# A change to a kernel

A Trainium2 kernel in Tile. Each change is traced through the code before it is run; then its result is given, and at the end why.

## The inputs

From the reference program:

~~~python
kernel_name = 'mk_cond_resid_d4_seqx_r4_20ee24'
~~~

The reference program's inputs, by name, type and shape:

~~~text
x: float32 [4, 512, 512]
cond_2048: float32 [4, 512]
L0_cond_W_emb: float32 [512, 1024]
L0_cond_b_emb: float32 [1024]
L0_cond_g_norm: float32 [512]
L0_cond_W_qkv: float32 [512, 1536]
L0_cond_g_q: float32 [32]
L0_cond_g_k: float32 [32]
L0_cond_W_out: float32 [512, 512]
L1_cond_W_ih: float32 [512, 1536]
L1_cond_W_hh: float32 [512, 1536]
L1_cond_b_ih: float32 [1536]
L1_cond_b_hh: float32 [1536]
L3_cond_b: float32 [512]
~~~

## The kernel

This version passes the check below.

~~~python
from contextlib import ExitStack
import concourse.bass as bass
import concourse.tile as tile
from concourse import mybir
from concourse.masks import make_identity
F16 = mybir.dt.float16
F32 = mybir.dt.float32
I32 = mybir.dt.int32
AF = mybir.ActivationFunctionType
ALU = mybir.AluOpType
AX = mybir.AxisListType
ENG = mybir.EngineType
B, T, D, H = 4, 512, 512, 16
P = 128
NB = T // 32
EPS = 1e-6
WS = 256.0
IWS = 1.0 / WS
KS_SCALE = 32.0
PE_SLOT = 1280
class Task:
    def __init__(self, name, deps=(), chunks=(), stages=(), acq=(), rel=(), settle=0, stage_lag=None, after=(), prio=0):
        self.name, self.deps, self.chunks, self.stages = name, list(deps), list(chunks), list(stages)
        self.acq, self.rel, self.settle = list(acq), list(rel), settle
        self.after = list(after)
        self.prio = prio
        self.ci = 0
        self.si = 0
        self.started = False
        self.pe_step = None
        self.next_stage = None
        self.done = None
        self.stage_lag = stage_lag or [1] * len(self.stages)
class Queue:
    def __init__(self, caps):
        self.free = dict(caps)
        self.pending = []
        self.step = 0
    def add(self, tasks):
        self.pending = sorted(self.pending + list(tasks), key=lambda t: t.prio)
    def _ready(self, t):
        return (all(d.done is not None and d.done <= self.step for d in t.deps)
                and all(d.started for d in t.after))
    def _start(self, t):
        if t.started:
            return True
        if not self._ready(t):
            return False
        need = {}
        for tag in t.acq:
            need[tag] = need.get(tag, 0) + 1
        if any(self.free[tag] < n for tag, n in need.items()):
            return False
        for tag in t.acq:
            self.free[tag] -= 1
        t.started = True
        return True
    def _finish_chunks(self, t):
        t.pe_step = self.step
        t.next_stage = self.step + (t.stage_lag[0] if t.stages else 0)
        if not t.stages:
            self._complete(t)
    def _complete(self, t):
        t.done = self.step + t.settle
        for tag in t.rel:
            self.free[tag] += 1
    def head(self, budget):
        left = dict(budget)
        for t in self.pending:
            if t.done is not None:
                continue
            if not t.chunks and not t.started and self._start(t):
                t.pe_step = self.step
                t.next_stage = self.step
                if not t.stages:
                    self._complete(t)
                    continue
            if t.started and t.ci >= len(t.chunks) and t.si < len(t.stages) and t.next_stage <= self.step:
                ops = t.stages[t.si]
                cost = {}
                for e, c, _ in ops:
                    cost[e] = cost.get(e, 0) + c
                if all(left.get(e, 1e9) >= c or left.get(e) == budget.get(e) for e, c in cost.items()):
                    for e, c, fn in ops:
                        if e in left:
                            left[e] -= c
                        fn()
                    t.si += 1
                    if t.si == len(t.stages):
                        self._complete(t)
                    else:
                        t.next_stage = self.step + t.stage_lag[t.si]
        self.pending = [t for t in self.pending if t.done is None]
    def pe(self, budget):
        left = budget
        for t in self.pending:
            if t.done is not None or t.ci >= len(t.chunks):
                continue
            if not self._start(t):
                continue
            while t.ci < len(t.chunks) and t.chunks[t.ci][0] <= left:
                c, fn = t.chunks[t.ci]
                fn()
                left -= c
                t.ci += 1
            if t.ci == len(t.chunks):
                self._finish_chunks(t)
        self.pending = [t for t in self.pending if t.done is None]
        return budget - left
    def flush(self, until):
        n = 0
        while not all(t.done is not None and t.done <= self.step for t in until):
            self.head({})
            self.pe(1e9)
            self.step += 1
            n += 1
            assert n < 10000, [t.name for t in until if t.done is None]
def body(ctx, tc, x, cond, W_emb, b_emb, g_norm, W_qkv, g_q, g_k, W_out, W_ih, W_hh, b_ih, b_hh, L3_b, out):
    nc = tc.nc
    PS = bass.MemoryType.PSUM
    cst = ctx.enter_context(tc.tile_pool(name="cst", bufs=1))
    drm = ctx.enter_context(tc.tile_pool(name="drm", bufs=1, space=bass.MemoryType.DRAM))
    pg = ctx.enter_context(tc.tile_pool(name="pg", bufs=1, space=PS))
    pb = ctx.enter_context(tc.tile_pool(name="pb", bufs=1, space=PS))
    X = pg.tile([P, 256], F32, name="X")
    Y = pg.tile([P, 128], F32, name="Y")
    def pm(name):
        return pb.tile([P, 512], F32, name=name, tag="m", bufs=2)
    ident = cst.tile([P, P], F32, name="ident")
    make_identity(nc, ident)
    bones = cst.tile([P, 4], F32, name="bones")
    nc.vector.tensor_reduce(bones, ident.rearrange("p (q s) -> p q s", q=4), AX.X, ALU.add)
    brow = cst.tile([P, 1], F32, name="brow")
    nc.vector.tensor_reduce(brow, ident.rearrange("p (q s) -> p q s", q=4)[:, :, 4:8], AX.XY, ALU.add)
    rows = cst.tile([34, P], F32, name="rows")
    VT = cst.tile([P, 34], F32, name="VT")
    gnT, beT, l3T = VT[:, 0:4], VT[:, 4:12], VT[:, 12:16]
    condT = VT[:, 16:32].rearrange("p (b j) -> p j b", j=4)
    gkk = cst.tile([P, 1], F32, name="gkk")
    def load_rows():
        nc.sync.dma_start(rows[16:32, :], cond.rearrange("b (j p) -> (b j) p", p=P))
        nc.sync.dma_start(rows[0:4, :], g_norm.rearrange("(j p) -> j p", p=P))
        nc.sync.dma_start(rows[4:12, :], b_emb.rearrange("(j p) -> j p", p=P))
        nc.sync.dma_start(rows[12:16, :], L3_b.rearrange("(j p) -> j p", p=P))
        for n, g in ((32, g_q), (33, g_k)):
            nc.sync.dma_start(rows[n:n + 1, :].rearrange("o (q s) -> o q s", q=4),
                              g.unsqueeze(0).unsqueeze(0).to_broadcast([1, 4, 32]))
        pvt = pm("pvt")
        nc.tensor.transpose(pvt[:, 0:34], rows, ident[0:34, 0:34])
        nc.vector.tensor_copy(VT, pvt[:, 0:34])
        nc.vector.tensor_tensor(gkk, VT[:, 32:33], VT[:, 33:34], ALU.mult)
        nc.vector.tensor_scalar(gkk, gkk, float(32.0 ** -0.5) * KS_SCALE, 1.0, ALU.mult, ALU.mult)
    AC = cst.tile([P, 4, 4], F32, name="AC")
    SC = cst.tile([P, 4, 4], F32, name="SC")
    RS = cst.tile([P, NB], F32, name="RS")
    Whi = cst.tile([P, 4, 4, 3, P], F16, name="Whi")
    Wlo = cst.tile([P, 4, 4, 3, P], F16, name="Wlo")
    V = cst.tile([P, 16, D], F32, name="V")
    bias = cst.tile([P, 3, 4, P], F32, name="bias")
    bhn = cst.tile([P, P], F32, name="bhn")
    zz = cst.tile([P, 512], F16, name="zz")
    ZT = [cst.tile([P, 2, 16, 4], F32, name=f"ZT{i}") for i in range(2)]
    D0 = [cst.tile([P, 16, 2], F32, name=f"D0{i}") for i in range(2)]
    CC = [cst.tile([P, 4, 4, 4], F16, name=f"CC{i}") for i in range(2)]
    for i in range(2):
        nc.gpsimd.memset(ZT[i], 1.0)
        nc.gpsimd.memset(ZT[i][:, :, :, 0:1], 0.0)
        nc.gpsimd.memset(D0[i], 0.0)
        nc.gpsimd.memset(CC[i], 0.0)
    nc.gpsimd.memset(zz, 0.0)
    for qq in range(4):
        nc.tensor.matmul(X[32 * qq:32 * qq + 32, :], zz[:, 0:32], zz[:, 0:256], start=True, stop=True, skip_group_check=True)
        nc.tensor.matmul(Y[32 * qq:32 * qq + 32, :], zz[:, 0:32], zz[:, 0:128], start=True, stop=True, skip_group_check=True)
    KD = drm.tile([2, 4, P, B, T], F16, name="KD")
    WD = {n: drm.tile([P, 2, 4, D], F16, name=f"WD{n}") for n in ("o", "q", "r", "z", "n")}
    GD = [drm.tile([4, B, 32, 3, P], F32, name=f"GD{i}") for i in range(NB)]
    def rsqrt(dst, v, n, pool, e):
        y = pool.tile([P, n], F32, name="nw_y", tag=f"nwy{n}", bufs=2)
        nc.vector.tensor_scalar(y.bitcast(I32), v.bitcast(I32), 1, None, ALU.logical_shift_right)
        nc.vector.tensor_scalar(y.bitcast(I32), y.bitcast(I32), -1.0, float(0x5F3759DF), ALU.mult, ALU.add)
        vh = pool.tile([P, n], F32, name="nw_v", tag=f"nwv{n}", bufs=2)
        e.tensor_scalar(vh, v, -0.5, 1.0, ALU.mult, ALU.mult)
        for it in range(3):
            t = pool.tile([P, n], F32, name="nw_t", tag=f"nwt{n}", bufs=2)
            e.tensor_tensor(t, y, y, ALU.mult)
            t2 = pool.tile([P, n], F32, name="nw_u", tag=f"nwu{n}", bufs=2)
            e.tensor_tensor(t2, t, vh, ALU.mult)
            o = dst if it == 2 else pool.tile([P, n], F32, name="nw_y", tag=f"nwy{n}", bufs=2)
            if e is nc.vector:
                e.scalar_tensor_tensor(o, t2, 1.5, y, ALU.add, ALU.mult)
            else:
                t3 = pool.tile([P, n], F32, name="nw_w", tag=f"nww{n}", bufs=2)
                e.tensor_scalar(t3, t2, 1.0, 1.5, ALU.mult, ALU.add)
                e.tensor_tensor(o, t3, y, ALU.mult)
            y = o
    EARLY = ("xT", "QS", "qh", "ql", "sq", "rv", "rq", "mx", "nb", "ls", "rqs", "nrq")
    ear = ctx.enter_context(tc.tile_pool(name="ear", bufs=1))
    def at(name, shape, dt=F32, bufs=1, tag=None):
        return (ear if name in EARLY else att).tile(shape, dt, name=name, tag=tag or name, bufs=bufs)
    def x_rows(i):
        return x[:, 32 * i:32 * i + 32, :]
    def load_x(i):
        xb = at("xb", [P, D])
        nc.sync.dma_start(xb, x_rows(i))
        return xb
    def transpose4(dst, src):
        for j in range(4):
            nc.tensor.transpose(dst[:, 128 * j:128 * j + 128], src[:, 128 * j:128 * j + 128], ident)
    def ab(t):
        return t.rearrange("p j b -> p (j b)").unsqueeze(2).to_broadcast([P, 16, 32])
    def lt(name, shape, dt=F32, bufs=1, tag=None):
        return lat.tile(shape, dt, name=name, tag=tag or name, bufs=bufs)
    KSC, WSC = {}, {}
    def load_ks(c):
        ks = lt("KS", [96, 2, B, T], F16, bufs=3)
        for part, src in ((0, 0), (1, 1), (2, 0)):
            nc.sync.dma_start(ks[32 * part:32 * part + 32],
                              KD[src, c // 2, 64 * (c % 2):64 * (c % 2) + 64].rearrange("(q d) b t -> d q b t", q=2))
        return ks
    def load_w(n):
        w = lt("WT", [P, 2, 4, D], F16, bufs=3)
        nc.sync.dma_start(w, WD[n])
        return w
    X1 = {}
    last = dict(S=[], TP=[], R=[])
    q_ = Queue(dict(m=2, s=3, O=1, P=4, PT=5, xb=1, xT=2, xn=1, QS=2, q=1, KS=3, WT=3, o=1, gi=1, x1=3, L=2))
    def block_tasks(i, first=False):
        tl = []
        s = {}
        def add(*a, pr, **k):
            t = Task(*a, prio=100 * i + pr, **k)
            tl.append(t)
            return t
        def ldx():
            s["xb"] = load_x(i)
        def mky():
            s["y"] = at("y", [P, D])
            nc.gpsimd.tensor_scalar(s["y"], s["xb"], RS[:, i:i + 1], 1.0, ALU.mult, ALU.mult)
        pre_tasks = []
        if not first:
            LX = add(f"LX{i}", pr=-72, acq=["xb", "xT"], stages=[[("DMA", 0, ldx)], [("Pool", 670, mky)]], stage_lag=[0, 2], settle=1)
        def t1a():
            s["px"] = pm("px")
            transpose4(s["px"], s["xb"])
        def t1b():
            s["py"] = pm("pyb")
            transpose4(s["py"], s["y"])
        def t1s0():
            s["xT"] = at("xT", [P, D], bufs=2)
            nc.scalar.activation(s["xT"], s["px"], AF.Copy)
        def t1s1():
            s["xn"] = at("xn", [P, D])
            nc.vector.tensor_tensor(s["xn"].rearrange("p (a t) -> p a t", t=32),
                                    s["py"].rearrange("p (a t) -> p a t", t=32), ab(AC), ALU.mult)
        def t1s2():
            xm = s["xn"]
            nc.gpsimd.tensor_tensor(xm.rearrange("p (a t) -> p a t", t=32),
                                    s["xn"].rearrange("p (a t) -> p a t", t=32), ab(SC), ALU.add)
            s["xh"] = at("xh", [P, 4, P], F16)
            s["xl"] = at("xl", [P, 4, P], F16)
            xf = s["xh"].rearrange("p j t -> p (j t)")
            nc.gpsimd.tensor_scalar(xf, xm, 1.0, 1.0, ALU.mult, ALU.mult)
            nc.gpsimd.tensor_tensor(s["xl"].rearrange("p j t -> p (j t)"), xm, xf, ALU.subtract)
        if not first:
            T1 = add(f"T1{i}", pr=-70, deps=[LX], acq=["m", "xn"], chunks=[(440, t1a)],
                     stages=[[("ACT", 480, t1s0)]], rel=["m"])
            T2 = add(f"T2{i}", pr=-69, deps=[T1], acq=["m"], chunks=[(440, t1b)],
                     stages=[[("DVE", 600, t1s1), ("Pool", 3200, t1s2)]], rel=["m", "xb"], settle=2)
        def ldw(n):
            def f():
                s["w" + n] = load_w(n)
            return f
        if not first:
            LQ = add(f"LQ{i}", pr=-68, acq=["WT"], deps=last["R"], stages=[[("DMA", 0, ldw("q"))]], settle=2)
        MMS = [(a, w, k) for a, w in ((0, 0), (1, 0), (0, 1)) for k in range(4)]
        def qch(j, part):
            def f():
                if j == 0 and part == 0:
                    s["pq"] = pm("pq")
                for n in range(4 * part, 4 * part + 4):
                        a, wi, k = MMS[n]
                        xa = s[("xh", "xl")[a]][:, k]
                        o = s["pq"][:, 128 * j:128 * j + 128]
                        if first:
                            xa, o = xa[:, :, 0:32], o.rearrange("p (b t) -> p b t", b=4)
                        nc.tensor.matmul(o, s["wq"][:, wi, k, 128 * j:128 * j + 128], xa, start=(n == 0), stop=(n == 11))
            return f
        def qs0():
            s["qh"] = at("qh", [P, 4, P], F16)
            s["sq"] = at("sq", [P, 4, P])
            f4 = s["pq"].rearrange("p (j t) -> p j t", j=4)
            nc.scalar.activation(s["qh"], f4, AF.Copy, scale=IWS)
            nc.scalar.activation(s["sq"], f4, AF.Square, scale=IWS)
        def qs1():
            s["ql"] = at("ql", [P, 4, P], F16)
            f4 = s["pq"].rearrange("p (j t) -> p j t", j=4)
            nc.vector.scalar_tensor_tensor(s["ql"], f4, IWS, s["qh"], ALU.mult, ALU.subtract)
        def qs2():
            s["QS"] = at("QS", [96, 4, 4, P], F16, bufs=2)
            for part, src in ((0, "qh"), (1, "qh"), (2, "ql")):
                for q in range(4):
                    nc.sync.dma_start(s["QS"][32 * part:32 * part + 32, :, q, :], s[src][32 * q:32 * q + 32])
        if not first:
            Q = add(f"Q{i}", pr=-67, deps=[T2, LQ], acq=["m", "q", "QS"], chunks=[(225, qch(j, u)) for j in range(4) for u in range(3)],
                    stages=[[("ACT", 960, qs0), ("DVE", 600, qs1), ("DMA", 0, qs2)]], rel=["m", "WT", "xn"])
        def rch():
            s["pr"] = pm("pr")
            for j in range(4):
                nc.tensor.matmul(s["pr"][:, 4 * j:4 * j + 4], s["sq"][:, j, :], bones, start=True, stop=True)
        def rs0():
            v = at("rv", [P, 16])
            nc.vector.tensor_scalar(v, s["pr"][:, 0:16], 1.0 / 32, EPS, ALU.mult, ALU.add)
            rq = at("rq", [P, 16])
            s["mx"] = at("mx", [P, 16], bufs=2)
            s["nb"] = at("nb", [P, 16], bufs=2)
            s["ls"] = at("ls", [P, 16], bufs=2)
            rsqrt(rq, v, 16, ear, nc.gpsimd)
            s["rqs"] = at("rqs", [P, 16], bufs=2)
            nc.gpsimd.tensor_scalar(s["rqs"], rq, 1.0 / KS_SCALE, 1.0, ALU.mult, ALU.mult)
            s["nrq"] = at("nrq", [P, 16], bufs=2)
            nc.gpsimd.tensor_scalar(s["nrq"], rq, -1.0 / KS_SCALE, 1.0, ALU.mult, ALU.mult)
        if first:
            R = Task("R0")
            R.started, R.done = True, 0
            for tag in ("xT", "QS", "L"):
                q_.free[tag] -= 1
        else:
            R = add(f"R{i}", pr=-66, deps=[Q], acq=["m", "L"], chunks=[(250, rch)], stages=[[("DVE", 240, rs0)]], rel=["m", "q"], settle=1)
        last["R"] = [R]
        s["ks"], s["PX"], s["PT"] = {}, {}, {}
        def ldk(j):
            def f():
                s["ks"][j] = load_ks(j)
            return f
        LK = {}
        STask = {}
        TPs = {}
        AVs = {}
        prev_av = None
        def sch(j, q):
            def f():
                t = pb.tile([P, 512], F32, name="ps", tag="s", bufs=3)
                s[("s", j, q)] = t
                for b in range(B):
                    nc.tensor.matmul(t[32 * b:32 * b + 32, :], s["QS"][:, j, q, 32 * b:32 * b + 32],
                                     s["ks"][2 * j + q // 2][:, q % 2, b, :], start=True, stop=True, skip_group_check=True)
            return f
        def smax(j, q):
            def f():
                h = 4 * j + q
                nc.vector.tensor_reduce(s["mx"][:, h:h + 1], s[("s", j, q)], AX.X, ALU.max)
                nc.vector.tensor_tensor(s["nb"][:, h:h + 1], s["mx"][:, h:h + 1], s["nrq"][:, h:h + 1], ALU.mult)
            return f
        def sexp(j, q):
            def f():
                h = 4 * j + q
                pe_ = at("PX", [P, D], bufs=4)
                s["PX"][h] = pe_
                nc.scalar.activation(pe_, s[("s", j, q)], AF.Exp, bias=s["nb"][:, h:h + 1], scale=s["rqs"][:, h:h + 1],
                                     accum_out=s["ls"][:, h:h + 1])
            return f
        def tpch(h):
            def f():
                s[("pt", h)] = pm("ptp")
                transpose4(s[("pt", h)], s["PX"][h])
            return f
        def tps(h):
            def f():
                s["PT"][h] = at("PT", [P, 4, P], bufs=5)
                nc.scalar.activation(s["PT"][h].rearrange("p k t -> p (k t)"), s[("pt", h)], AF.Copy)
            return f
        def avch(h, half):
            def f():
                if h == 0 and half == 0:
                    s["po"] = pb.tile([P, 512], F32, name="po", tag="O", bufs=1)
                for kt in (2 * half, 2 * half + 1):
                    for b in range(B):
                        nc.tensor.matmul(s["po"][32 * b:32 * b + 32, 32 * h:32 * h + 32],
                                         s["PT"][h][:, kt, 32 * b:32 * b + 32], V[:, 4 * b + kt, 32 * h:32 * h + 32],
                                         start=(kt == 0), stop=(kt == 3), skip_group_check=True)
            return f
        for j in range(4):
            for q in range(4):
                h = 4 * j + q
                if q % 2 == 0:
                    lk = add(f"LK{i}.{h}", pr=20 + 2 * h, acq=["KS"], stages=[[("DMA", 0, ldk(h // 2))]], settle=3)
                STask[h] = add(f"S{i}.{h}", pr=20 + 2 * h, deps=[R, lk], acq=["s", "P"], after=last["S"], chunks=[(280, sch(j, q))],
                               stages=[[("DVE", 730, smax(j, q))], [("ACT", 720, sexp(j, q))]],
                               rel=["s"] + (["KS"] if q % 2 == 1 else []))
                last["S"] = [STask[h]]
                TPs[h] = add(f"TP{i}.{h}", pr=20 + 2 * h, deps=[STask[h]], after=last["TP"], acq=["m", "PT"], chunks=[(440, tpch(h))],
                             stages=[[("ACT", 490, tps(h))]], rel=["m", "P"])
                last["TP"] = [TPs[h]]
                dep = [TPs[h]] + ([prev_av] if prev_av else [])
                AVs[h] = add(f"AV{i}.{h}", pr=20 + 2 * h, deps=dep, chunks=[(228, avch(h, 0)), (228, avch(h, 1))],
                             acq=["O"] if h == 0 else [], rel=["PT"])
                prev_av = AVs[h]
        def on():
            rl = at("rl", [P, 16])
            nc.vector.reciprocal(rl, s["ls"])
            s["o"] = at("o", [P, D])
            nc.vector.tensor_tensor(s["o"].rearrange("p (h d) -> p h d", h=16), s["po"].rearrange("p (h d) -> p h d", h=16),
                                    rl.unsqueeze(2).to_broadcast([P, 16, 32]), ALU.mult)
        ON = add(f"ON{i}", pr=60, deps=[AVs[15]], acq=["o"], stages=[[("DVE", 800, on)]], stage_lag=[1], rel=["O", "QS", "L"])
        def toch():
            s["pto"] = pm("pto")
            transpose4(s["pto"], s["o"])
        def tos():
            s["oT"] = at("oT", [P, D])
            nc.scalar.activation(s["oT"], s["pto"], AF.Copy)
            s["oh"] = at("oh", [P, 4, P], F16)
            s["ol"] = at("ol", [P, 4, P], F16)
            of = s["oh"].rearrange("p j t -> p (j t)")
            nc.gpsimd.tensor_scalar(of, s["oT"], 1.0, 1.0, ALU.mult, ALU.mult)
            nc.gpsimd.tensor_tensor(s["ol"].rearrange("p j t -> p (j t)"), s["oT"], of, ALU.subtract)
        TO = add(f"TO{i}", pr=61, deps=[ON], acq=["m"], chunks=[(440, toch)], stages=[[("ACT", 480, tos)]], rel=["m"], settle=1)
        LO = add(f"LO{i}", pr=62, acq=["WT"], deps=[AVs[8]], stages=[[("DMA", 0, ldw("o"))]], settle=2)
        def woch(j, part):
            def f():
                if j == 0 and part == 0:
                    s["pw"] = pm("pw")
                for n in range(4 * part, 4 * part + 4):
                        a, wi, k = MMS[n]
                        xa = ("oh", "ol")[a]
                        nc.tensor.matmul(s["pw"][:, 128 * j:128 * j + 128], s["wo"][:, wi, k, 128 * j:128 * j + 128],
                                         s[xa][:, k, :], start=(n == 0), stop=(n == 11))
            return f
        def wos():
            xa = s["oT"]
            nc.vector.scalar_tensor_tensor(xa, s["pw"], IWS, s["oT"], ALU.mult, ALU.add)
            X1[i] = lt("x1", [P, D], bufs=3)
            nc.gpsimd.tensor_tensor(X1[i], xa, s["xT"], ALU.add)
            s["x1h"] = at("x1h", [P, 4, P], F16)
            s["x1l"] = at("x1l", [P, 4, P], F16)
            xf = s["x1h"].rearrange("p j t -> p (j t)")
            nc.gpsimd.tensor_scalar(xf, X1[i], 1.0, 1.0, ALU.mult, ALU.mult)
            nc.gpsimd.tensor_tensor(s["x1l"].rearrange("p j t -> p (j t)"), X1[i], xf, ALU.subtract)
        WO = add(f"WO{i}", pr=63, deps=[TO, LO], acq=["m", "x1"], chunks=[(225, woch(j, u)) for j in range(4) for u in range(3)],
                 stages=[[("DVE", 600, wos)]], rel=["m", "WT", "xT", "o"], settle=2)
        gis = []
        for g, n in enumerate("rzn"):
            LG = add(f"LG{i}{n}", pr=64, acq=["WT"], deps=[AVs[12]] + (gis[-1:] if g > 1 else []),
                     stages=[[("DMA", 0, ldw(n))]], settle=2)
            def gch(g, n, part):
                def f():
                    if part == 0:
                        s["pgi" + n] = pm("pgi")
                    a, wi, k = MMS[part]
                    nc.tensor.matmul(s["pgi" + n], s[("x1h", "x1l")[a]][:, k, :], s["w" + n][:, wi, k, :],
                                     start=(part == 0), stop=(part == 11))
                return f
            def gst(g, n):
                def f():
                    gs = at("gs", [P, 4, P])
                    nc.vector.tensor_tensor(gs.rearrange("p q c -> p (q c)"), s["pgi" + n],
                                            bias[:, g].rearrange("p q c -> p (q c)"), ALU.add)
                    nc.sync.dma_start(GD[i][:, :, :, g, :].rearrange("q b t c -> (b t) q c"), gs)
                return f
            gis.append(add(f"GI{i}{n}", pr=64, deps=[WO, LG], acq=["m", "gi"], chunks=[(217, gch(g, n, p)) for p in range(12)],
                           stages=[[("DVE", 600, gst(g, n))]], rel=["m", "WT", "gi"], settle=1))
        if not first:
            return tl
        def xt(xb):
            def f():
                s["xb"] = xb
                t1a()
            return f
        def qall(w, XHL):
            def f():
                s["wq"], (s["xh"], s["xl"]) = w, XHL[0]
                for j in range(4):
                    for u in range(3):
                        qch(j, u)()
            return f
        def qst():
            qs0()
            qs1()
            qs2()
        return dict(tasks=tl, xt=xt, xts=t1s0, q=qall, qs=qst, r=rch, rs=rs0)
    bt = block_tasks(0, True)
    need = {0: bt["tasks"]}
    with ExitStack() as pre_ctx:
        pre = pre_ctx.enter_context(tc.tile_pool(name="pre", bufs=1))
        pre_ctx.enter_context(tc.manual_schedule(engines={ENG.PE, ENG.DVE, ENG.Activation, ENG.Pool, ENG.SP}))
        def pt(name, shape, dt=F32, bufs=1, tag=None):
            return pre.tile(shape, dt, name=name, tag=tag or name, bufs=bufs)
        def stage(src):
            w = pt("wst", [P, 2, D], bufs=5)
            nc.sync.dma_start(w, src)
            return w
        def rows_k(w, c0, k):
            return w[128 * k:128 * k + 128, c0:c0 + 1024].rearrange("p (g c) -> p g c", g=2)
        def rows_2k(w, c0, m):
            return w[256 * m:256 * m + 256, c0:c0 + 512].rearrange("(k p) c -> p k c", p=P)
        XS = {}
        def load_xp(i):
            XS[i] = pt("xp", [P, D], bufs=8)
            nc.sync.dma_start(XS[i], x_rows(i))
        for i in range(4):
            load_xp(i)
        WE = [stage(rows_k(W_emb, 0, 0))]
        load_rows()
        WE += [stage(rows_k(W_emb, 0, k)) for k in range(1, 4)]
        WKV = pt("WKV", [P, 2, 4, 2, D], F16)
        def scale_shift():
            pss = pb.tile([P, 512], F32, name="pss", tag="s", bufs=3)
            for c in range(8):
                for k in range(4):
                    nc.tensor.matmul(pss[:, 4 * c:4 * c + 4], WE[k][:, c // 4, 128 * (c % 4):128 * (c % 4) + 128],
                                     condT[:, k, :], start=(k == 0), stop=(k == 3))
            ss = pt("ss", [P, 8, 4])
            nc.vector.tensor_tensor(ss, pss[:, 0:32].rearrange("p (c b) -> p c b", b=4),
                                    beT.unsqueeze(2).to_broadcast([P, 8, 4]), ALU.add)
            nc.vector.scalar_tensor_tensor(AC, ss[:, 0:4, :], 1.0, gnT.unsqueeze(2).to_broadcast([P, 4, 4]),
                                           ALU.add, ALU.mult)
            nc.vector.tensor_copy(SC, ss[:, 4:8, :])
        sq_ = {}
        def x_sq(kt, c):
            if c == 0:
                sq_[kt] = pt("ssq", [P, 4], bufs=2)
            junk = pt("junk", [P, D])
            nc.scalar.activation(junk, XS[4 * kt + c], AF.Square, accum_out=sq_[kt][:, c:c + 1])
        def x_newton(kt):
            v = pt("ssv", [P, 4], bufs=2)
            nc.vector.tensor_scalar(v, sq_[kt], 1.0 / D, EPS, ALU.mult, ALU.add)
            rsqrt(RS[:, 4 * kt:4 * kt + 4], v, 4, pre, nc.vector)
        YS, PY, XN, XHL = {}, {}, {}, {}
        def x_y(i):
            YS[i] = XS[i]
            nc.scalar.activation(YS[i], XS[i], AF.Copy, scale=RS[:, i:i + 1])
        def x_t(i):
            PY[i] = pm("py")
            transpose4(PY[i], YS[i])
        def x_n(i, e):
            kt = i // 4
            if i % 4 == 0:
                XHL[kt] = (pt("XH", [P, 4, B, P], F16, bufs=2), pt("XL", [P, 4, B, P], F16, bufs=2))
            XN[i] = pt("xnp", [P, D], bufs=3)
            xn = XN[i].rearrange("p (a t) -> p a t", t=32)
            nc.vector.tensor_tensor(xn, PY[i].rearrange("p (a t) -> p a t", t=32), ab(AC), ALU.mult)
            e.tensor_tensor(xn, xn, ab(SC), ALU.add)
        def x_hl(i):
            kt, c = i // 4, i % 4
            xm4 = XN[i].rearrange("p (j b t) -> p j b t", j=4, b=4)
            XH, XL = XHL[kt]
            nc.scalar.activation(XH[:, :, :, 32 * c:32 * c + 32], xm4, AF.Copy)
            nc.gpsimd.tensor_tensor(XL[:, :, :, 32 * c:32 * c + 32], xm4, XH[:, :, :, 32 * c:32 * c + 32], ALU.subtract)
        for c in range(4):
            x_sq(0, c)
        bt["xt"](XS[0])()
        bt["xts"]()
        x_newton(0)
        W4 = [stage(rows_k(W_qkv, 512, k)) for k in range(4)]
        for i in range(4, 8):
            load_xp(i)
        def kv_split(k):
            nc.scalar.activation(WKV[:, 0, k], W4[k], AF.Copy, scale=WS)
            nc.vector.scalar_tensor_tensor(WKV[:, 1, k], W4[k], WS, WKV[:, 0, k], ALU.mult, ALU.subtract)
        for c in range(4):
            x_y(c)
        x_t(0)
        x_t(1)
        scale_shift()
        for c in range(4):
            x_n(c, nc.vector)
            if c < 2:
                x_t(c + 2)
            x_hl(c)
            kv_split(c)
        def half(n, src, c0, m):
            def f(w):
                if n == "q":
                    o = wq[:, :, 2 * m:2 * m + 2]
                else:
                    o = pt("wsp", [P, 2, 2, D], F16, bufs=2)
                nc.scalar.activation(o[:, 0], w, AF.Copy, scale=WS)
                nc.vector.scalar_tensor_tensor(o[:, 1], w, WS, o[:, 0], ALU.mult, ALU.subtract)
                return [(WD[n][:, :, 2 * m:2 * m + 2, :], o)]
            return rows_2k(src, c0, m), f
        def permuted(w, scales):
            w2 = pt("w2", [P, 2, 4, P], bufs=2)
            for u in range(2):
                nc.scalar.activation(w2[:, u].rearrange("p q (j s) -> p q j s", j=4),
                                     w[:, u].rearrange("p (j q s) -> p q j s", j=4, q=4), AF.Copy, scale=scales[u])
            return w2
        def ih(gates, k, scale):
            def f(w):
                w2 = permuted(w, (scale, scale)).rearrange("p u q c -> p u (q c)")
                o = pt("wsp", [P, 2, 2, D], F16, bufs=2)
                nc.gpsimd.tensor_scalar(o[:, 0], w2, 1.0, 1.0, ALU.mult, ALU.mult)
                nc.vector.tensor_tensor(o[:, 1], w2, o[:, 0], ALU.subtract)
                if len(gates) == 2:
                    return [(WD[g][:, :, k, :], o[:, :, u, :]) for u, g in enumerate(gates)]
                return [(WD[gates][:, :, 2 * k:2 * k + 2, :], o)]
            return (rows_k(W_ih, 0, k) if len(gates) == 2 else rows_2k(W_ih, 1024, k)), f
        def hh(g, k):
            def f(w):
                w2 = permuted(w, (WS, WS))
                if g == 0:
                    v2, hi, lo = w2.rearrange("p g q c -> p q g c"), Whi[:, k, :, 0:2, :], Wlo[:, k, :, 0:2, :]
                else:
                    v2, hi, lo = w2, Whi[:, 2 * k:2 * k + 2, :, 2, :], Wlo[:, 2 * k:2 * k + 2, :, 2, :]
                nc.gpsimd.tensor_scalar(hi, v2, 1.0, 1.0, ALU.mult, ALU.mult)
                nc.vector.tensor_tensor(lo, v2, hi, ALU.subtract)
                return []
            return (rows_k(W_hh, 0, k) if g == 0 else rows_2k(W_hh, 1024, k)), f
        def gate_bias(g):
            def f(w):
                w2 = permuted(w, (WS if g < 2 else 2 * WS, WS))
                nc.gpsimd.tensor_tensor(bias[:, g], w2[:, 0], w2[:, 1], ALU.add)
                if g == 2:
                    for qq in range(4):
                        nc.gpsimd.tensor_scalar(bhn[32 * qq:32 * qq + 32, :], w2[32 * qq:32 * qq + 32, 1, qq, :],
                                                brow[32 * qq:32 * qq + 32], 1.0, ALU.mult, ALU.mult)
                return []
            return g, f
        wq = pt("wq", [P, 2, 4, D], F16)
        later = ([half("q", W_qkv, 0, m) for m in range(2)] + [half("o", W_out, 0, m) for m in range(2)]
                 + [ih("rz", k, WS) for k in range(4)] + [ih("n", m, 2 * WS) for m in range(2)] + [gate_bias(g) for g in range(3)]
                 + [hh(0, k) for k in range(4)] + [hh(2, m) for m in range(2)])
        def later_load(n):
            src = later[n][0]
            if not isinstance(src, int):
                return stage(src)
            w = pt("wst", [P, 2, D], bufs=5)
            for u, srcv in enumerate((b_ih, b_hh)):
                nc.sync.dma_start(w[:, u], srcv[512 * src:512 * src + 512].unsqueeze(0).to_broadcast([P, 512]))
            return w
        vec = {g: [] for g in range(64)}
        tr = {g: [] for g in range(64)}
        KV4 = {}
        def proj(g):
            kt, b, v = g // 8, g % 4, (g % 8) // 4
            p = pb.tile([P, 512], F32, name="pkv", tag="s", bufs=3)
            XH, XL = XHL[kt]
            n = 0
            for k in range(4):
                for (xa, wi) in ((XH, 0), (XL, 0), (XH, 1)):
                    nc.tensor.matmul(p, xa[:, k, b, :], WKV[:, wi, k, v, :], start=(n == 0), stop=(n == 11))
                    n += 1
            return p
        def k_evac(p, kt, b):
            def f():
                if b == 0:
                    KV4[kt] = pt("kv4", [P, 4, 16], bufs=2)
                kr = pt("Kr", [P, D], bufs=4)
                KV4[kt, b] = kr
                nc.scalar.activation(kr, p, AF.Copy, scale=IWS)
                sk = pt("sk", [P, D])
                nc.gpsimd.tensor_tensor(sk, kr, kr, ALU.mult)
                KV4[kt, b, "s"] = sk
            return f
        def k_red(kt, b):
            def f():
                nc.vector.tensor_reduce(KV4[kt][:, b], KV4[kt, b, "s"].rearrange("p (h d) -> p h d", h=16), AX.X, ALU.add)
            return f
        def k_newton(kt):
            def f():
                kw = pt("kw", [P, 64], bufs=1)
                nc.vector.tensor_scalar(kw, KV4[kt].rearrange("p b h -> p (b h)"), 1.0 / 32, EPS, ALU.mult, ALU.add)
                rk = pt("rk", [P, 64], bufs=2)
                rsqrt(rk, kw, 64, pre, nc.vector)
                KV4[kt, "r"] = rk
            return f
        def k_norm(kt, b):
            def f():
                kn = pt("kn", [P, D], bufs=2)
                KV4[kt, b, "n"] = kn
                nc.vector.tensor_tensor(kn.rearrange("p (h d) -> p h d", h=16),
                                        KV4[kt, b].rearrange("p (h d) -> p h d", h=16),
                                        KV4[kt, "r"][:, 16 * b:16 * b + 16].unsqueeze(2).to_broadcast([P, 16, 32]), ALU.mult)
            return f
        def k_t(kt, b):
            def f():
                KV4[kt, b, "t"] = pm("pkt")
                transpose4(KV4[kt, b, "t"], KV4[kt, b, "n"])
            return f
        def k_out(kt, b):
            def f():
                K12 = pt("K12", [P, 2, 4, P], F16, bufs=3)
                p3 = KV4[kt, b, "t"].rearrange("p (j t) -> p j t", j=4)
                nc.scalar.activation(K12[:, 0], p3, AF.Copy, scale=gkk)
                nc.vector.scalar_tensor_tensor(K12[:, 1], p3, gkk, K12[:, 0], ALU.mult, ALU.subtract)
                KV4[kt, b, "o"] = K12
            return f
        def k_store(kt, b):
            def f():
                for part in range(2):
                    nc.sync.dma_start(KD[part, :, :, b, 128 * kt:128 * kt + 128].rearrange("j p t -> p j t"),
                                      KV4[kt, b, "o"][:, part])
            return f
        def v_evac(p, kt, b):
            def f():
                nc.scalar.activation(V[:, 4 * b + kt, :], p, AF.Copy, scale=IWS)
            return f
        def on(d, g, *fs):
            d[g].extend(fs)
        for kt in range(4):
            g0 = 8 * kt
            if kt < 3:
                i0 = 4 * kt + 4
                if kt < 2:
                    on(vec, g0 + 6, *[lambda i=i0 + 4 + c: load_xp(i) for c in range(4)])
                on(vec, g0, *[lambda kt=kt, c=c: x_sq(kt + 1, c) for c in range(4)], lambda kt=kt: x_newton(kt + 1))
                for c in range(4):
                    on(vec, g0 + 1 + c, lambda i=i0 + c: x_y(i))
                    on(tr, g0 + 1 + c, lambda i=i0 + c: x_t(i))
                    on(vec, g0 + 2 + c, lambda i=i0 + c: x_n(i, nc.gpsimd))
                    on(vec, g0 + 3 + c, lambda i=i0 + c: x_hl(i))
            for b in range(4):
                on(vec, g0 + b + 2, k_red(kt, b))
            on(vec, g0 + 5, k_newton(kt))
            on(vec, g0 + 6, *[k_norm(kt, b) for b in range(4)])
            on(tr, g0 + 6, k_t(kt, 0), k_t(kt, 1))
            on(tr, g0 + 7, k_t(kt, 2), k_t(kt, 3))
            on(vec, g0 + 7, k_out(kt, 0), k_out(kt, 1))
            on(vec, g0 + 8, k_store(kt, 0), k_store(kt, 1), k_out(kt, 2), k_out(kt, 3))
            on(vec, g0 + 9, k_store(kt, 2), k_store(kt, 3))
        on(tr, 7, bt["q"](wq, XHL))
        on(vec, 8, bt["qs"])
        on(tr, 8, bt["r"])
        on(vec, 9, bt["rs"])
        LW, ST = {}, {}
        slots = [g for g in range(2, 32) if g % 8 not in (5, 6)]
        for n in range(len(later)):
            def comp(n=n):
                ST[n] = later[n][1](LW[n])
            def store(n=n):
                for dst, o in ST[n]:
                    nc.sync.dma_start(dst, o)
            def load(n=n):
                LW[n] = later_load(n)
            on(vec, slots[n] - 2, load)
            on(vec, slots[n], comp)
            on(vec, slots[n] + 1, store)
        ev = None
        for g in range(34):
            p = proj(g) if g < 32 else None
            if ev:
                ev()
            for fn in vec[g]:
                fn()
            for fn in tr[g]:
                fn()
            ev = (v_evac if (g % 8) // 4 else k_evac)(p, g // 8, g % 4) if g < 32 else None
    att = ctx.enter_context(tc.tile_pool(name="att", bufs=1, reuse_waits="tile"))
    lat = ctx.enter_context(tc.tile_pool(name="lat", bufs=1, reuse_waits="tile"))
    def scan_constants():
        for g in G:
            nc.gpsimd.memset(g, 0.0)
            nc.gpsimd.tensor_scalar(g[:, :, 2, :], bhn.unsqueeze(1).to_broadcast([P, 4, P]), 1.0, 1.0, ALU.mult, ALU.mult)
        for tl_ in (x2b[1], x3b[1]):
            nc.gpsimd.memset(tl_, 0.0)
    G = [lt(f"G{i}", [P, 4, 3, P]) for i in range(2)]
    x2b = [lt(f"x2b{i}", [P, 16, 35]) for i in range(2)]
    x3b = [lt(f"x3b{i}", [P, 16, 35]) for i in range(2)]
    with tc.manual_schedule(engines={ENG.PE, ENG.DVE, ENG.Activation, ENG.Pool, ENG.SP}):
        scan_constants()
        q_.add(need[0])
        q_.flush(need[0])
    for i in range(1, NB):
        need[i] = block_tasks(i)
        q_.add(need[i])
    wk = ctx.enter_context(tc.tile_pool(name="wk", bufs=3))
    def load_g(c):
        g, i, t0_ = G[c % 2], c // 8, 4 * (c % 8)
        for qq in range(4):
            nc.sync.dma_start(g[32 * qq + 4:32 * qq + 8, :, 0:2, :], GD[i][qq, :, t0_:t0_ + 4, 0:2, :])
            nc.sync.dma_start(g[32 * qq + 8:32 * qq + 12, :, 2, :], GD[i][qq, :, t0_:t0_ + 4, 2, :])
    f = lambda a: a.rearrange("p a k -> p (a k)")
    def dup(v):
        return v.rearrange("p (k b) -> p k b", k=4).unsqueeze(2).to_broadcast([P, 4, 2, 4])
    def seedX(t):
        nc.scalar.activation(X.rearrange("p (g c) -> p g c", g=2), G[(t // 4) % 2][:, t % 4, 0:2, :], AF.Copy)
    def seedY(t):
        nc.scalar.activation(Y, G[(t // 4) % 2][:, t % 4, 2, :], AF.Copy)
    def prep(A, HS, t):
        Bt = wk.tile([P, 4, 4, 4], F16, name="Bt", tag="Bt")
        HH = wk.tile([P, 16], F32, name="HH", tag="HH")
        nc.vector.tensor_tensor(Bt[:, :, 0:4:3, :], dup(HS[:, :, 1]), dup(A[:, :, 1]), ALU.subtract)
        nc.scalar.activation(Bt[:, :, 1:3, :], dup(A[:, :, 1]), AF.Copy)
        nc.scalar.activation(CC[t % 2][:, :, 0:4:3, :], dup(A[:, :, 1]), AF.Copy)
        nc.gpsimd.tensor_scalar(HH, HS[:, :, 1], 0.5, 1.0, ALU.mult, ALU.mult)
        return Bt, HH
    HSB = {}
    def conv_tasks(i):
        s = {}
        a, pa = x2b[i % 2], x2b[(i + 1) % 2]
        c, pc = x3b[i % 2], x3b[(i + 1) % 2]
        def f0():
            e = nc.gpsimd
            e.tensor_scalar(a[:, :, 0:3], pa[:, :, 32:35], 1.0, 1.0, ALU.mult, ALU.mult)
            e.tensor_scalar(c[:, :, 0:3], pc[:, :, 32:35], 1.0, 1.0, ALU.mult, ALU.mult)
            e.tensor_tensor(a[:, :, 3:35], X1[i].rearrange("p (a t) -> p a t", t=32),
                            HSB[i].rearrange("p (a t) -> p a t", t=32), ALU.add)
        def taps(which, jp, ks):
            def g():
                for k in ks:
                    for j in (2 * jp, 2 * jp + 1):
                        J = slice(4 * j, 4 * j + 4)
                        if which == 0:
                            nc.vector.scalar_tensor_tensor(c[:, J, 3:35], a[:, J, k:k + 32], condT[:, j, k:k + 1],
                                                           a[:, J, 3:35] if k == 0 else c[:, J, 3:35], ALU.mult, ALU.add)
                        else:
                            x4 = s["x4"].rearrange("p (a t) -> p a t", t=32)
                            nc.vector.scalar_tensor_tensor(x4[:, J, :], c[:, J, k:k + 32], condT[:, j, k:k + 1],
                                                           x4[:, J, :], ALU.mult, ALU.add)
            return g
        def f1():
            s["x4"] = lt("x4", [P, D])
            x4 = s["x4"].rearrange("p (a t) -> p a t", t=32)
            for j in range(4):
                J = slice(4 * j, 4 * j + 4)
                nc.gpsimd.tensor_scalar(x4[:, J, :], c[:, J, 3:35], 1.0, l3T[:, j:j + 1], ALU.mult, ALU.add)
        def conv(w):
            return [[("DVE", 400, taps(w, jp, (k,)))] for jp in range(2) for k in range(4)]
        C1 = Task(f"C1{i}", prio=100 * i + 258, stages=[[("Pool", 1600, f0)]] + conv(0) + [[("Pool", 1100, f1)]] + conv(1),
                  acq=["cv"], rel=["x1"])
        def toc():
            s["px4"] = pm("px4")
            transpose4(s["px4"], s["x4"])
        def tos():
            ob = lt("ob", [P, D], tag="x4")
            nc.scalar.activation(ob, s["px4"], AF.Copy)
            nc.sync.dma_start(out[:, 32 * i:32 * i + 32, :], ob)
        TX = Task(f"TX{i}", prio=100 * i + 258, deps=[C1], acq=["m"], chunks=[(440, toc)], stages=[[("ACT", 480, tos)]], rel=["m", "cv"])
        return [C1, TX]
    q_.free["cv"] = 1
    load_g(0)
    HS = wk.tile([P, 16, 2], F32, name="HS", tag="HS")
    nc.vector.memset(HS, 0.0)
    nc.vector.tensor_copy(HS[:, :, 1].rearrange("p (j b) -> p j b", j=4), condT)
    A = wk.tile([P, 16, 2], F16, name="A", tag="A")
    nc.vector.tensor_copy(A, HS)
    seedX(0)
    seedY(0)
    with tc.manual_schedule(engines={ENG.PE, ENG.DVE, ENG.Activation, ENG.Pool, ENG.SP}):
        Bt, HH = prep(A, HS, 0)
        for t in range(T):
            i = t // 32
            zt, d0, Ct = ZT[t % 2], D0[t % 2], CC[t % 2]
            if t % 32 == 0:
                HSB[i] = lt("hsb", [P, D], bufs=2)
                if i > 0:
                    q_.add(conv_tasks(i - 1))
            if t % 4 == 0 and t + 4 < T:
                c = t // 4 + 1
                if c % 8 == 0:
                    q_.flush(need[c // 8])
                load_g(c)
            q_.head(dict(DVE=1350, ACT=1900, Pool=3300))
            def mm(dst, lhs, M, W, k, cols):
                for qq in range(4):
                    nc.tensor.matmul(dst[32 * qq:32 * qq + M, :], lhs, W[:, k, qq, cols, :], start=False, stop=True,
                                     skip_group_check=True)
            for k in range(4):
                mm(X, A[:, 4 * k:4 * k + 4, 1], 4, Wlo, k, slice(0, 2))
            for k in range(4):
                mm(X, Bt[:, k, 0:2, :].rearrange("p s b -> p (s b)"), 8, Whi, k, slice(0, 2))
            for k in range(4):
                mm(Y, Ct[:, k].rearrange("p s b -> p (s b)"), 16, Wlo, k, 2)
            for k in range(4):
                mm(Y, Bt[:, k].rearrange("p s b -> p (s b)"), 16, Whi, k, 2)
            TX = wk.tile([P, 8, 32], F32, name="TX", tag="TX", bufs=2)
            nc.vector.transpose(TX.rearrange("p a r -> p (a r)"), X)
            S = wk.tile([P, 2, 16], F32, name="S", tag="S")
            nc.vector.tensor_tensor(S.rearrange("p g (j b) -> p g j b", j=4),
                                    TX[:, :, 0:4].rearrange("p (g j) b -> p g j b", g=2),
                                    TX[:, :, 4:8].rearrange("p (g j) b -> p g j b", g=2), ALU.add)
            nc.scalar.activation(zt[:, :, :, 2], S, AF.Tanh, scale=0.5 * IWS)
            if t + 1 < T:
                seedX(t + 1)
            TY = wk.tile([P, 2, 4, 4, 4], F32, name="TY", tag="TY", bufs=2)
            nc.vector.transpose(TY.rearrange("p h j b k -> p j h k b"), Y.rearrange("p (j h k b) -> p j h k b", j=4, h=2, k=4))
            nc.vector.tensor_scalar(d0[:, :, 1], zt[:, 1, :, 2], -0.5, 0.5, ALU.mult, ALU.add)
            N = wk.tile([P, 16, 4], F32, name="N", tag="N")
            nc.vector.tensor_tensor_scan(f(N), f(zt[:, 0]), TY[:, 0].rearrange("p j b k -> p (j b k)"), 0.0, ALU.mult, ALU.add)
            D1 = wk.tile([P, 16, 2], F32, name="D1", tag="D1")
            nc.vector.scalar_tensor_tensor(D1[:, :, 1], zt[:, 1, :, 2], 1.0, HH, ALU.add, ALU.mult)
            if t + 1 < T:
                seedY(t + 1)
            nc.scalar.activation(D1[:, :, 0], N[:, :, 3], AF.Tanh, scale=0.5 * IWS)
            if q_.pe(PE_SLOT) < 220:
                warm = pm("warm")
                nc.tensor.matmul(warm[0:32, :], zz[:, 0:32], zz, start=True, stop=True)
            An = wk.tile([P, 16, 2], F16, name="A", tag="A")
            HSn = wk.tile([P, 16, 2], F32, name="HS", tag="HS")
            nc.vector.tensor_tensor_scan(f(An), f(d0), f(D1), 0.0, ALU.mult, ALU.add)
            nc.vector.tensor_tensor_scan(f(HSn), f(d0), f(D1), 0.0, ALU.mult, ALU.add)
            A, HS = An, HSn
            if t + 1 < T:
                Bt, HH = prep(A, HS, t + 1)
            nc.gpsimd.tensor_scalar(HSB[i].rearrange("p (a t) -> p a t", t=32)[:, :, t % 32], HS[:, :, 1], 1.0, 1.0,
                                    ALU.mult, ALU.mult)
            q_.step += 1
        ct = conv_tasks(NB - 1)
        q_.add(ct)
        q_.flush(ct)
_INS = ["x", "cond_2048", "L0_cond_W_emb", "L0_cond_b_emb", "L0_cond_g_norm", "L0_cond_W_qkv", "L0_cond_g_q",
        "L0_cond_g_k", "L0_cond_W_out", "L1_cond_W_ih", "L1_cond_W_hh", "L1_cond_b_ih", "L1_cond_b_hh", "L3_cond_b"]
def kernel(**inputs):
    import numpy as np
    import concourse.bacc as bacc
    from concourse.bass_utils import run_bass_kernel_spmd
    arrays = {n: np.ascontiguousarray(np.asarray(inputs[n])) for n in _INS}
    nc = bacc.Bacc("TRN2", target_bir_lowering=False, num_devices=1)
    args = [nc.dram_tensor(f"in_{n}_dram", a.shape, mybir.dt.from_np(a.dtype), kind="ExternalInput").ap()
            for n, a in arrays.items()]
    args.append(nc.dram_tensor("out_0_dram", (B, T, D), F32, kind="ExternalOutput").ap())
    with tile.TileContext(nc) as tc:
        with ExitStack() as ctx:
            body(ctx, tc, *args)
    if not nc.is_finalized():
        nc.finalize()
    r = run_bass_kernel_spmd(nc, [{f"in_{n}_dram": a for n, a in arrays.items()}], core_ids=[0])
    return r.results[0]["out_0_dram"]
~~~

## The check

Each version is built for the chip and then run in the instruction-level simulator with its race detector on. The run must end, and the outputs must be finite and agree with the reference within bounds. A version can fail by a data race, a semaphore race, a deadlock, NaN or inf, wrong values, a read of memory that it has not written, or a refusal by the build. The simulator fills memory that was never written with NaN and refuses most reads of bytes that still belong to an earlier tile. Tile gives a tile its slot at its first write; tiles of one tag take their slots in the order in which the code first writes them, while other ready work may be reordered; a deadlock over slots is found when the kernel is built.

## Change 1, to the kernel above

~~~diff
--- before.py
+++ after.py
@@ -498,19 +498,29 @@
             nc.sync.dma_start(XS[i], x_rows(i))
         for i in range(4):
             load_xp(i)
-        WE = [stage(rows_k(W_emb, 0, 0))]
-        load_rows()
-        WE += [stage(rows_k(W_emb, 0, k)) for k in range(1, 4)]
+        WE = [V[:, 2 * k:2 * k + 2, :] for k in range(4)]
+        for k in range(4):
+            nc.sync.dma_start(WE[k], rows_k(W_emb, 0, k))
+            if k == 0:
+                load_rows()
         WKV = pt("WKV", [P, 2, 4, 2, D], F16)
         def scale_shift():
             pss = pb.tile([P, 512], F32, name="pss", tag="s", bufs=3)
-            for c in range(8):
-                for k in range(4):
-                    nc.tensor.matmul(pss[:, 4 * c:4 * c + 4], WE[k][:, c // 4, 128 * (c % 4):128 * (c % 4) + 128],
-                                     condT[:, k, :], start=(k == 0), stop=(k == 3))
+            nc.tensor.matmul(pss[:, 0:256], zz[:, 0:128], zz[:, 0:256], start=True, stop=True, skip_group_check=True)
+            for k in range(4):
+                for u in range(4):
+                    nc.tensor.matmul(pss[32 * u:32 * u + 4, 0:256], condT[:, k, :],
+                                     WE[k][:, u // 2, 256 * (u % 2):256 * (u % 2) + 256],
+                                     start=False, stop=(k == 3), skip_group_check=True)
+            sr = pt("junk", [P, D])[:, 0:256]
+            nc.vector.tensor_copy(sr, pss[:, 0:256])
+            pst = pb.tile([P, 512], F32, name="pst", tag="s", bufs=3)
+            for v in range(2):
+                nc.tensor.transpose(pst[:, 128 * v:128 * v + 128], sr[:, 128 * v:128 * v + 128], ident)
             ss = pt("ss", [P, 8, 4])
-            nc.vector.tensor_tensor(ss, pss[:, 0:32].rearrange("p (c b) -> p c b", b=4),
-                                    beT.unsqueeze(2).to_broadcast([P, 8, 4]), ALU.add)
+            nc.vector.tensor_tensor(ss.rearrange("p (u v) b -> p u v b", u=4),
+                                    pst[:, 0:256].rearrange("p (v u r) -> p u v r", v=2, u=4)[:, :, :, 0:4],
+                                    beT.rearrange("p (u v) -> p u v", u=4).unsqueeze(3).to_broadcast([P, 4, 2, 4]), ALU.add)
             nc.vector.scalar_tensor_tensor(AC, ss[:, 0:4, :], 1.0, gnT.unsqueeze(2).to_broadcast([P, 4, 4]),
                                            ALU.add, ALU.mult)
             nc.vector.tensor_copy(SC, ss[:, 4:8, :])
~~~

### Trace

1. Hunks in order.
 - `WE` moves from four `wst` slots of pool `pre` to views `V[:, 2 * k:2 * k + 2, :]` of constant tile `V`. The loads become explicit `dma_start`s, with `load_rows()` still after the first.
 - `scale_shift` swaps operands: `condT[:, k, :]` is now stationary and `WE[k]` moving. Output goes to `pss[32 * u:32 * u + 4, 0:256]` (tag `s`, one bank) after a zero matmul over `pss[:, 0:256]`.
 - `sr` is a new allocation of tag `junk` (1 buffer), filled from `pss`.
 - `pst` is a new tile of tag `s` (3 buffers), filled by two transposes.
 - The add into `ss` reads `pst` through a permuted view and `beT` as `[P,4,2,4]`.

2. Load shapes. `rows_k(W_emb, 0, k)` takes rows 128k..128k+127 and columns 0..1023 as `[128, 2, 512]`. `V[:, 2k:2k+2, :]` is `[128, 2, 512]` since D = 512. k = 0 covers V rows 0,1, k = 1 covers 2,3, and k = 3 covers 6,7. Both sides are F32, so the SP queue does no cast. Shapes agree.

3. Is V clobbered while `WE` is live, or left holding weights? The other writer is `nc.scalar.activation(V[:, 4 * b + kt, :], p, AF.Copy, scale=IWS)`. Its first call, kt = 0, b = 0, is for g = 4 and is called in trip g = 5, after `scale_shift()` in code. It writes V row 0, which the `WE[0]` matmuls read. It is the same named tile, so Tile records the write-after-read and orders ACT after PE. Over kt = 0..3 and b = 0..3 the index 4b + kt takes all of 0..15, so every row of weights is replaced. `avch` reads V only in tasks flushed after the preamble, and by then the projections are its last recorded writers. The aliasing closes.

4. Removed `wst` slots. The old order took four slots for `WE` and one for `W4[0]`; `W4[1]` then waited on PE. Now `W4[0..3]` take four of five slots. `later_load(0)` at g = 0 takes the fifth, and `later_load(1)` at g = 1 needs `W4[0]`, whose readers are in `kv_split(0)`, earlier in code. The SP queue gains no wait on something behind it.

5. Zero matmul. `zz` is `[P, 512]` F16, memset by Pool before the X and Y matmuls. `zz[:, 0:128]` gives M = 128, so the output is 128 partitions × 256 fp32, 1 KiB of one bank. The Trainium skill's PSUM page states that a first matmul clears the bits of the whole bank over the quadrants written, and that the write sets them on its columns. After it, columns 0..255 hold zeros with bits set in all four quadrants. The following `start=False` matmuls therefore add.

6. Accumulating loop. At k = 0, u = 0: stationary `condT[:, 0, :]` is `[128, 4]` with step 4 elements, moving `WE[0][:, 0, 0:256]`, output partitions 0..3. At k = 1, u = 2: moving `WE[1][:, 1, 0:256]`, partitions 64..67. At k = 3, u = 3: moving `WE[3][:, 1, 256:512]`, partitions 96..99. Contraction is 128 on both sides, and start partitions 0/32/64/96 are column tile positions. `avch` already issues fp32 matmuls at those four positions, and a stepped stationary operand appears as `A[:, 4 * k:4 * k + 4, 1]`. All row tiles are the full 128 rows, so the collision between different row tiles does not apply; columns tiles may share a bank. `condT` comes from `VT`, copied in `load_rows()` earlier.

7. Is the mixed group a fault, with fp16 zeros opened and stopped and then fp32 added? `last_mm` has no effect on the bits, per the same page. `skip_group_check=True` is on both, and X is likewise cleared by an fp16 `zz` matmul then accumulated with `start=False, stop=True`. The bits are per fp32 output column, whatever the input dtype. Adding to 0 gives the product sum. Closed.

8. Values. `pss[32u+b, r]` is the embedding of batch b at column 512·(u//2) + 256·(u%2) + r = 256u + r. With r = 128v + i, the old chunk index is c = 2u + v. Rows 32u+4..32u+31 are zero from step 5, so `sr` is wholly written and finite, and the transposes bring in no NaN.

9. `junk`. Before `sr`, the tag's tiles were those of `x_sq(0, 0..3)`, written by ACT and never read. The DVE copy waits for the last ACT write through the slot. The next user is `x_sq(1, 0)` in trip g = 0, which must wait for the PE transposes of `sr`. Those precede it in code and depend only on the DVE copy. First writes follow code order: four ACT, one DVE, then ACT. No cycle forms. `[P, D]` matches the tag's size, so space does not grow.

10. Tag `s`. `pss` takes slot 0, `pst` slot 1, the first `pkv` slot 2, the second slot 0 again, freed by the copy into `sr`. The third waits for the add into `ss`, which DVE reaches before `x_n(0, nc.vector)`. PE order is: matmuls, wait for DVE copy, transposes. DVE needs only PE work already issued. The two `m` slots held by `PY[0]` and `PY[1]` are not touched here.

11. Transposes. `pst[i, 128v + 32u + b] = sr[32u + b, 128v + i]`. The second transpose clears bits but not data, and nothing accumulates. The view `(v u r)` with v = 2, u = 4 gives r = 32, sliced 0:4 to `[P,4,2,4]`. `ss` as `(u v) b` places c = 2u + v: u = 0, v = 1 gives chunk 1; u = 3, v = 1 gives chunk 7. `beT` split `(u v)` matches. Only one input is PSUM, with three free dimensions, as `prep` uses.

12. Columns of `pst` the add reads lie inside 0..255, all written by two 128-wide transposes. `AC` and `SC` then read `ss` chunks 0..3 and 4..7 unchanged.

13. No fault stands. The riskiest new access is staging weights in V, closed by the tracked write in `v_evac` and its covering all 16 rows; the next is the start-less accumulation, closed by the zero matmul over all 128 partitions. The forecast is that the version passes.

Verdict before the run: it passes the check (chance of passing: 91 in 100).

### Result

The version passed the check.

## Why change 1 passed

A near version deadlocked:

~~~text
DeadlockException: Deadlock detected!
Tile pst_256 (needed by I-257, InstMatmult from kernel.py::519) is waiting for a slot of tag 'm' of pool 'pb' (bufs=2); all of that tag's slots are held by py_226, py_231.
Tile wst_371 (needed by I-372, InstDMACopy from kernel.py::489) is waiting for a slot of tag 'wst' (without tag= or offset=, a tile's tag is its name) of pool 'pre' (bufs=5); all of that tag's slots are held by wst_206, wst_208, wst_210, wst_212, wst_350.
If the tiles on a line above must be live at the same time, raise bufs= for their tag or give some of them another tag.
  line 920, in kernel: with tile.TileContext(nc) as tc:
~~~

From that version to this one:

~~~diff
--- before.py
+++ after.py
@@ -515,5 +515,5 @@
             sr = pt("junk", [P, D])[:, 0:256]
             nc.vector.tensor_copy(sr, pss[:, 0:256])
-            pst = pm("pst")
+            pst = pb.tile([P, 512], F32, name="pst", tag="s", bufs=3)
             for v in range(2):
                 nc.tensor.transpose(pst[:, 128 * v:128 * v + 128], sr[:, 128 * v:128 * v + 128], ident)
~~~

The easiest place to break is the tag from which `scale_shift` takes `pst`. Just before it the code runs `x_t(0)` and `x_t(1)`, and each takes a tile of tag `m`, which has `bufs=2`. Those tiles are released only after `x_n(0, nc.vector)` and `x_n(1, nc.vector)` read `PY`. Both readers multiply by `ab(AC)`, and `AC` comes from `ss`, which comes from `pst`. So `pst` must not need an `m` slot.

The passing line `pst = pb.tile([P, 512], F32, name="pst", tag="s", bufs=3)` draws on a tag that holds only `pss` at that point.

The near version used `pm("pst")`. Its message names the cycle: `pst_256` waits for tag `m`, held by `py_226` and `py_231`. The second line of the message is likely fallout: with `x_n(0)` stuck, `kv_split(0)` is not reached, so the `wst` slots stay held and `wst_371` waits.

The deciding rule, that a tile waits for a slot of its tag while all of that tag's slots are held, here by `PY` tiles whose last readers are not done, comes from the message and the code. Staging in `V` and the zero-matmul accumulation also came out right in the simulator; the chip was not run.

The trace in hindsight. The forecast was right. Step 10 decided it: `pss` and `pst` take two of the three `s` slots, and "The two `m` slots held by `PY[0]` and `PY[1]` are not touched here." The near version fails on exactly those two slots. Step 13 names staging in `V` as the riskiest access, while the run points to the tag of `pst`. The message's five held `wst` tiles fit step 4's count of four `W4` tiles plus `later_load(0)`. The pass settles, for the simulator, the reuse of `V` in step 3, the accumulation in steps 5 to 7 and the permuted view in step 11.

To carry over. When a change adds a PSUM tile to a step, list which tiles hold each slot of its tag at that point, and, if all of the slots are held, check that at least one of them can be released without the new tile's own result and without anything that `manual_schedule` puts behind the new tile's write on its engine.
